# A change to a kernel

A Trainium2 kernel in raw Bass. Each change is traced through the code before it is run; then its result is given, and at the end why.

## The inputs

From the reference program:

~~~python
kernel_name = 'mk_seq_preln_d1_jaxref_r4_864439'
_drawn_inputs = setup_inputs
def setup_inputs(seed: int=0):
    np.random.seed(seed)
    _w = jnp.asarray
    def _L0_attn_setup():
        import jax, jax.numpy as jnp
        import numpy as np
        EPS = 1e-08
        def elu_feature_map(x):
            return jax.nn.elu(x) + 1.0
        key = jax.random.key(seed)
        ks = jax.random.split(key, 5)
        B, S, D = (2, 1024, 256)
        scale = 1.0 / np.sqrt(D).astype(np.float32)
        x = jax.random.normal(ks[0], (B, S, D), dtype=jnp.float32)
        Wq = jax.random.normal(ks[1], (D, D), dtype=jnp.float32) * scale
        Wk = jax.random.normal(ks[2], (D, D), dtype=jnp.float32) * scale
        Wv = jax.random.normal(ks[3], (D, D), dtype=jnp.float32) * scale
        Wo = jax.random.normal(ks[4], (D, D), dtype=jnp.float32) * scale
        return {'x': x, 'Wq': Wq, 'Wk': Wk, 'Wv': Wv, 'Wo': Wo}
    _L0_attn_in = _L0_attn_setup()
    def _L0_ffn_setup():
        import jax, jax.numpy as jnp
        import numpy as np
        E, H, I = (8, 256, 128)
        NG, TKG, TOPK = (4, 2, 4)
        SCALE = 2.5
        def _mlp(x, wg, wu, wd):
            return jax.nn.silu(x @ wg) * (x @ wu) @ wd
        key = jax.random.key(seed)
        ks = jax.random.split(key, 8)
        s = 0.02
        return {'hidden_states': jax.random.normal(ks[0], (32, 64, H), jnp.float32), 'gate_w': jax.random.normal(ks[1], (E, H), jnp.float32) * np.float32(np.sqrt(2.0 / H)), 'correction_bias': jnp.zeros((E,), jnp.float32), 'Wg': jax.random.normal(ks[2], (E, H, I), jnp.float32) * s, 'Wu': jax.random.normal(ks[3], (E, H, I), jnp.float32) * s, 'Wd': jax.random.normal(ks[4], (E, I, H), jnp.float32) * s, 'Wg_s': jax.random.normal(ks[5], (H, I), jnp.float32) * s, 'Wu_s': jax.random.normal(ks[6], (H, I), jnp.float32) * s, 'Wd_s': jax.random.normal(ks[7], (I, H), jnp.float32) * s}
    _L0_ffn_in = _L0_ffn_setup()
    _d = {'L0_attn_x': _L0_attn_in['x'], 'L0_attn_Wq': _L0_attn_in['Wq'], 'L0_attn_Wk': _L0_attn_in['Wk'], 'L0_attn_Wv': _L0_attn_in['Wv'], 'L0_attn_Wo': _L0_attn_in['Wo'], 'L0_ffn_gate_w': _L0_ffn_in['gate_w'], 'L0_ffn_correction_bias': _L0_ffn_in['correction_bias'], 'L0_ffn_Wg': _L0_ffn_in['Wg'], 'L0_ffn_Wu': _L0_ffn_in['Wu'], 'L0_ffn_Wd': _L0_ffn_in['Wd'], 'L0_ffn_Wg_s': _L0_ffn_in['Wg_s'], 'L0_ffn_Wu_s': _L0_ffn_in['Wu_s'], 'L0_ffn_Wd_s': _L0_ffn_in['Wd_s']}
    _x0 = _d['L0_attn_x']
    _d['L0_attn_x'] = jax.random.normal(jax.random.fold_in(jax.random.key(seed), 1), (16, 512, 256), dtype=_x0.dtype)
    del _x0
    return _d
def setup_inputs(seed=0):
    import zlib
    import numpy as np
    out = dict(_drawn_inputs(seed))
    spreads = {'L0_ffn_correction_bias': (0.0, 0.8)}
    factors = {'L0_attn_Wq': 4.311,
     'L0_ffn_gate_w': 4.889,
     'L0_ffn_Wg': 3.602,
     'L0_ffn_Wu': 3.56,
     'L0_ffn_Wd': 3.563,
     'L0_ffn_Wg_s': 4.876,
     'L0_ffn_Wu_s': 4.775,
     'L0_ffn_Wd_s': 4.799}
    for name, (base, spread) in spreads.items():
        noise = np.random.default_rng([zlib.crc32(name.encode()), seed]).standard_normal(out[name].shape)
        drawn = base * np.exp(spread * noise) if base else spread * noise
        out[name] = jnp.asarray(drawn.astype(out[name].dtype))
    for name, factor in factors.items():
        out[name] = (out[name] * factor).astype(out[name].dtype)
    return out
~~~

## The kernel

This version passes the check below. Parts that the changes do not touch are left out, as marked.

~~~python
import concourse.bass as bass
from concourse import mybir
from contextlib import ExitStack
import numpy as np
B, S, D = 16, 512, 256
H, DH = 16, 16
E, FF = 8, 128
GROUPS, TOP_GROUPS, TOP_K = 4, 2, 4
ROUTE_SCALE = 2.5
LN_EPS, ATT_EPS, ROUTE_EPS = 1e-5, 1e-8, 1e-20
P = 128
# ... lines 12 to 44 stand in the diff
def linear_attention_moe(nc, x, w_qkvo, w_gate_up, w_down, w_router, bias, consts, out):
    f32, f32r = mybir.dt.float32, mybir.dt.float32r
    ALU, ACT, AX = mybir.AluOpType, mybir.ActivationFunctionType, mybir.AxisListType
    ctx = ExitStack()
    with ctx:
        def sb(name, shape, dt=f32):
            return ctx.enter_context(nc.sbuf_tensor(name, shape, dt))
        def ps(name, shape):
            return ctx.enter_context(nc.psum_tensor(name, shape, f32))
        def sem(name):
            return ctx.enter_context(nc.semaphore(name))
        wa_hi, wa_lo = (sb(f"wa_{n}", [P, KC, 4 * D], f32r) for n in ("hi", "lo"))
        wg_hi, wg_lo = (sb(f"wg_{n}", [P, SLOTS, 2, KC, FF], f32r) for n in ("hi", "lo"))
        wd_hi, wd_lo = (sb(f"wd_{n}", [P, SLOTS, D], f32r) for n in ("hi", "lo"))
        wr_parts = sb("wr_parts", [P, KC, 2, E], f32r)
        wr_raw = sb("wr_raw", [P, KC, E])
        bias_sb = sb("bias_sb", [P, E])
# ... lines 62 to 102 stand in the diff
        w_rec = sb("w_rec", [P, SUBS])
# ... lines 104 to 113 stand in the diff
        x_v = x.rearrange("b (s p) d -> b p s d", p=P)
        out_v = out.rearrange("b (s p) d -> b p s d", p=P)
        staged = [sem(f"staged{i}") for i in range(2)]
# ... lines 117 to 123 stand in the diff
        turn_hi = sem("turn_hi")
        exp_done = sem("exp_done")
        relu_done = sem("relu_done")
# ... lines 127 to 134 stand in the diff
        cw_ready = sem("cw_ready")
        cw_stored = sem("cw_stored")
        cw_loaded = [sem(f"cw_loaded{i}") for i in range(CW)]
        cw_used = sem("cw_used")
# ... lines 139 to 145 left out
        chain_a, chain_e = sem("chain_a"), sem("chain_e")
        def wait(eng, s, value):
            if isinstance(value, int) and value <= 0:
                return
            eng.wait_ge(s, value)
        def wait_filled(eng, b, part):
            eng.wait_ge(filled, USES * b + USE[part] + 1)
        def wait_drained(eng, b, *parts, fill=None):
            need = [0, 0]
            for part in parts:
                n = USE[part]
                need[n % 2] = max(need[n % 2], n // 2 + 1)
            if fill:
                n = USE[fill]
                need[n % 2] = max(need[n % 2], n // 2)
            for j in range(2):
                if need[j] or (fill and USE[fill] % 2 == j):
                    wait(eng, drained[j], USES // 2 * b + need[j])
# ... lines 164 to 169 stand in the diff
                step(SCHEDULE, k * 2 + 1, k, 1)
                step(SCHEDULE, k * 2 + 2, k + 1, 0)
            step(EXPERTS, B - 1, (B - 1) // 2, 1)
        PIECES = []
# ... lines 174 to 181 left out
        for s in range(0, SLOTS, 4):
            n = min(4, SLOTS - s)
            PIECES.append((w_down[:, s * D:(s + n) * D], n * D,
# ... lines 185 to 190 stand in the diff
            def load_x(b):
                sp.dma_start(x_in[:, :, :], x_v[b] if isinstance(b, int) else
                             x_v[bass.ds(b, 1)].rearrange("a p s d -> p (a s) d")).then_inc(x_loaded, 16)
# ... lines 194 to 196 left out
            sp.dma_start(wr_raw[:, :, :], w_router).then_inc(small_in, 16)
            for n, (src, cols, _, _) in enumerate(PIECES):
                if n >= 2:
                    sp.wait_ge(split_lo, n - 1)
# ... lines 201 to 208 stand in the diff
                        load_cw(b, parity, i + CW)
                    elif name == "ln2_stats":
                        wait_drained(sp, a, ("wo", 1))
                        next_x(a)
                    elif name == "weights_turn":
                        wait_drained(sp, a, ("weights_turn", 0))
                        sp.dma_start(cw_dram[pa].rearrange("e (s p) -> (e s) p", p=P), cw_t[:, :])\
                            .then_inc(cw_stored, 16)
                    elif name == "result":
                        sp.wait_ge(y_drained, 2 * b + 2)
                        sp.dma_start(out_v[b] if isinstance(b, int) else
                                     out_v[bass.ds(b, 1)].rearrange("a p s d -> p (a s) d"),
                                     x_mid[parity][:, :, :]).then_inc(out_sent[parity], 16)
            def next_x(a):
                load_x((a + 1) % B)
            def load_cw(b, parity, e):
# ... lines 225 to 227 left out
                sp.dma_start(cw_all[:, e % CW, :], cw_dram[parity, e].partition_broadcast(P))\
                    .then_inc(cw_loaded[e % CW], 16)
            run(step, sp)
            sp.wait_ge(out_sent[0], 16 * (B // 2))
            sp.wait_ge(out_sent[1], 16 * (B // 2))
# ... lines 233 to 243 stand in the diff
                    if e == 0:
                        act.wait_ge(g_drained, 2 * SLOTS * b + 2)
                    else:
                        act.wait_ge(cw_used, E * b + e)
# ... lines 248 to 255 stand in the diff
                        nc.scalar.activation(et[:, i % ET, :], g_bank[2 * i % GB][:, :], ACT.Tanh,
                                             scale=0.5).then_inc(tanh_done, 1)
                    elif name == "split":
# ... lines 259 to 281 stand in the diff
                        nc.scalar.activation(expo[:, n % 2, :], expo[:, n % 2, :], ACT.Exp, scale=-1.0)\
# ... lines 283 to 286 left out
                    elif name == "q_split":
                        wait_drained(act, a, ("q", i))
                        for j in range(2):
                            nc.scalar.activation(q_hi[:, i, j, :], qf[:, i, :], ACT.Copy,
                                                 scale=cst[:, C_EO + j:C_EO + j + 1]).then_inc(q_hi_done, 1)
                    elif name == "k_turn":
                        wait_filled(act, a, part)
# ... lines 294 to 299 stand in the diff
                            .then_inc(expn_done, 1)
                    elif name == "weights_turn":
                        wait_filled(act, a, part)
                        wait(act, cw_stored, 16 * a)
                        nc.scalar.activation(cw_t[:, :], bank_of(part)[0:E * SUBS, 0:P], ACT.Copy)\
                            .then_inc(drained[USE[part] % 2], 1)
# ... lines 306 to 312 stand in the diff
                    if e == 0:
                        return
                    r = (e - 1) % CW
                    pool.wait_ge(cw_loaded[r], 16 * (E // CW * b + (e - 1) // CW + 1))
                    pool.wait_ge(g_drained, 2 * SLOTS * b + 2 * e + 2)
                    nc.gpsimd.tensor_tensor(et[:, e % ET, :], et[:, e % ET, :], cw_all[:, r, :], ALU.mult)\
                        .then_inc(cw_used, 1)
                def h_low(e):
                    pool.wait_ge(h_hi_done, SLOTS * b + e + 1)
                    nc.gpsimd.tensor_tensor(h_lo[:, e % HR, :], et[:, e % ET, :],
                                            h_hi[:, e % HR, :].bitcast(f32), ALU.subtract)\
                        .then_inc(h_lo_done, 1)
                for name, i in parts:
                    if name == "up":
# ... lines 327 to 355 stand in the diff
                    m0, m1, v0, v1 = (stats[:, :, j] for j in (1, 4, 2, 5))
                    nc.vector.tensor_tensor(m_sum[:, :], m0, m1, ALU.add)
                    nc.vector.tensor_tensor(m_dif[:, :], m0, m1, ALU.subtract)
                    link(nc.vector.tensor_tensor(v_sum[:, :], v0, v1, ALU.add))
                    nc.vector.tensor_scalar(mean[:, :], m_sum[:, :], 0.5, None, ALU.mult)
                    nc.vector.scalar_tensor_tensor(m_dif[:, :], m_dif[:, :], 0.25, m_dif[:, :],
                                                   ALU.mult, ALU.mult)
# ... lines 363 to 369 stand in the diff
                                                       rstd[:, s:s + 1], ALU.subtract, ALU.mult)
                    last.then_inc(norm_ready, 1)
                def beaten(values, n, cmp, eq, before, rank):
# ... lines 373 to 376 left out
                    link(nc.vector.tensor_tensor(cmp[:, :, :, 1, :], eq[:, :, :, :],
                                                 before.unsqueeze(1).broadcast_to([P, SUBS, n, n]),
                                                 ALU.mult))
# ... lines 380 to 387 stand in the diff
                                                       g_bank[2 * i % GB][:, :], ALU.add, ALU.mult)\
# ... lines 389 to 395 left out
                    elif name == "result":
                        dve.wait_ge(down_done, SLOTS * b + SLOTS)
                        for j in range(2):
                            xm = x_mid[parity][:, 2 * j:2 * j + 2, :]
# ... lines 400 to 417 stand in the diff
                    elif name in ("k", "q"):
                        n = 2 * i + (name == "q")
                        dve.wait_ge(exp_done, 4 * a + n + 1)
                        dst = kf if name == "k" else qf
# ... lines 422 to 428 left out
                    elif name == "q_split":
                        for j in range(2):
                            dve.wait_ge(q_hi_done, 4 * a + 2 * i + j + 1)
                            nc.vector.scalar_tensor_tensor(q_lo[:, i, j, :], qf[:, i, :],
                                                           cst[:, C_EO + j:C_EO + j + 1],
                                                           q_hi[:, i, j, :].bitcast(f32),
                                                           ALU.mult, ALU.subtract).then_inc(q_lo_done, 1)
# ... lines 436 to 467 stand in the diff
                            wait(dve, out_sent[pa], 16 * half_of(b, half, parity))
                        nc.vector.tensor_tensor(x_mid[pa][:, 2 * i:2 * i + 2, :],
# ... lines 470 to 478 left out
                    elif name == "route":
# ... lines 480 to 497 left out
                        link(nc.vector.reciprocal(w_rec[:, :], w_sum[:, :]))
                        nc.vector.scalar_tensor_tensor(cw[:, :, :].rearrange("p e s -> p s e"), w_sel[:, :, :],
# ... lines 500 to 507 stand in the diff
        @block.tensor
        def _(pe):
# ... lines 510 to 517 left out
            WA, WG, WD = (wa_hi, wa_lo), (wg_hi, wg_lo), (wd_hi, wd_lo)
            AT = (at_hi, at_lo)
            ALL = slice(None)
            def step(parts, b, half, parity):
                a, pa = b + 1, 1 - parity
                XT, XA = (xt_hi[parity], xt_lo[parity]), (xt_hi[pa], xt_lo[pa])
                for name, i in parts:
                    part = (name, i)
                    if name in BANKED:
                        bk = bank_of(part)
# ... lines 528 to 534 stand in the diff
                        for kc in range(KC):
                            last = product(g_bank[n % GB][:, :], cols(WG, ALL, i, n % 2, kc, ALL),
                                           cols(XT, ALL, kc, ALL), kc == 0, kc == KC - 1)
                        last.then_inc(g_filled, 1)
                    elif name == "down":
# ... lines 540 to 544 left out
                        for s in range(SUBS):
                            last = product(y_bank[s // 2][:, s % 2, :],
                                           (h_hi[:, i % HR, s * P:(s + 1) * P], h_lo[:, i % HR, s * P:(s + 1) * P]),
# ... lines 548 to 561 stand in the diff
                                                       norm[:, s, (i % 2) * P:(i % 2 + 1) * P], ident)
                        last.then_inc(filled, 1)
                    elif name in ("v", "wo"):
                        if name == "v":
                            wait_drained(pe, a, ("turn", 0), ("turn", 1), fill=part)
# ... lines 567 to 573 stand in the diff
                            for kc in range(KC):
                                last = product(bk[:, j * D:(j + 1) * D], cols(AT, ALL, kc, slice(s * P, (s + 1) * P)),
# ... lines 576 to 584 left out
                    elif name == "k_turn":
                        wait_drained(pe, a, ("k", i), fill=part)
                        for c in range(SUBS - 1):
                            last = nc.tensor.transpose(bk[:, c * P:(c + 1) * P], kf[:, i, c * P:(c + 1) * P], ident)
                        last.then_inc(filled, 1)
# ... lines 590 to 597 stand in the diff
                        wait_drained(pe, a, fill=part)
# ... lines 599 to 601 left out
                        for j in range(2):
                            cs = slice((c0 + j) * P, (c0 + j + 1) * P)
                            last = product(bk[:, j * 2 * P:(j + 1) * 2 * P].rearrange("p (h q) -> p h q", h=2),
                                           (k_hi[rows, m, cs], k_lo[rows, m, cs]),
# ... lines 606 to 633 stand in the diff
                            ss = slice(s * P, (s + 1) * P)
                            dst = bk[:, s * 2 * E:(s + 1) * 2 * E]
                            for kc in range(KC):
# ... lines 637 to 639 left out
                                last = nc.tensor.matmul(dst[:, 0:E], XA[1][:, kc, ss], wr_parts[:, kc, 0, :],
                                                        start=False, stop=(kc == KC - 1), skip_group_check=True)
                        last.then_inc(filled, 1)
                    elif name == "weights_turn":
                        wait_drained(pe, a, fill=part)
                        pe.wait_ge(cw_ready, a + 1)
# ... lines 646 to 671 stand in the diff
    from concourse.bass_utils import run_bass_kernel_spmd
    g = {k.removeprefix("L0_"): np.asarray(v) for k, v in inputs.items()}
    qkvo = np.concatenate([g["attn_" + n].T for n in ("Wq", "Wk", "Wv", "Wo")], axis=1)
    gate = np.concatenate([g["ffn_Wg_s"][None], g["ffn_Wg"]])
    up = np.concatenate([g["ffn_Wu_s"][None], g["ffn_Wu"]])
    down = np.concatenate([g["ffn_Wd_s"][None], g["ffn_Wd"]])
# ... lines 678 to 697 left out
~~~

## The check

Each version is built for the chip and then run in the instruction-level simulator with its race detector on. The run must end, and the outputs must be finite and agree with the reference within bounds. A version can fail by a data race, a semaphore race, a deadlock, NaN or inf, wrong values, a read of memory that it has not written, or a refusal by the build. The simulator fills memory that was never written with NaN and refuses most reads of bytes that still belong to an earlier tile.

## Change 1, to the kernel above

~~~diff
--- before.py
+++ after.py
@@ -12,33 +12,49 @@
 SUBS = S // P
 KC = D // P
 MH = P // DH
-VW = DH + 1
+PAIRS = H // 2
 PER_G = E // GROUPS
 SLOTS = E + 1
 ET, HR, CW, SM, GB = 3, 3, 4, 8, 3
-def score_parts(m, half):
-    out = [("state", m * SUBS + c) for c in (2 * half, 2 * half + 1) if c]
-    return out + [("scores", 4 * (2 * m + half) + g) for g in range(4)]
-def value_parts(m, half):
-    return [("values", 2 * m + half)]
+def scores(j, g):
+    return [("scores", 4 * j + g)]
+def values(j, g):
+    return [("values", 4 * j + g)]
+def states(m):
+    return [("state", m * SUBS + c) for c in range(1, SUBS)]
+def scores_and_values(j, between):
+    out = []
+    for g in range(4):
+        out += scores(j, g) + values(j - 1, g)
+        out += between.get(g, [])
+    return out
 SCHEDULE = (
-    [("ln1_stats", 0), ("gate", 0), ("up", 0), ("ln1_apply", 0), ("split", 0), ("gate", 1), ("up", 1),
-     ("turn", 0), ("turn", 1), ("split", 1), ("down", 0), ("gate", 2),
-     ("v", 0), ("k", 0), ("v", 1), ("q", 0), ("k_split", 0), ("up", 2), ("k_turn", 0),
-     ("q_split", 0), ("k", 1), ("split", 2), ("q", 1), ("down", 1), ("k_split", 1), ("q_split", 1), ("k_turn", 1)]
-    + score_parts(0, 0) + [("gate", 3)] + value_parts(0, 0) + [("up", 3)]
-    + score_parts(0, 1) + [("down", 2), ("split", 3)] + value_parts(0, 1) + [("gate", 4)]
-    + score_parts(1, 0) + [("up", 4)] + value_parts(1, 0) + [("split", 4), ("down", 3)]
-    + score_parts(1, 1) + [("gate", 5)] + value_parts(1, 1) + [("up", 5), ("down", 4), ("split", 5), ("gate", 6)]
-    + [("turn", 2), ("turn", 3), ("up", 6), ("down", 5), ("wo", 0), ("wo", 1), ("split", 6), ("ln2_stats", 0),
-       ("gate", 7), ("up", 7), ("ln2_apply", 0), ("split", 7), ("down", 6),
-       ("turn", 4), ("turn", 5), ("gate", 8), ("router", 0), ("up", 8), ("route", 0), ("split", 8),
-       ("down", 7), ("down", 8), ("weights_turn", 0), ("result", 0)]
+    [("gate", 0), ("up", 0), ("turn", 0), ("turn", 1), ("split", 0), ("gate", 1),
+     ("k", 0), ("q", 0), ("up", 1), ("k", 1), ("q", 1), ("k_split", 0), ("q_split", 0), ("split", 1),
+     ("down", 0), ("v", 0), ("v", 1), ("k_split", 1), ("q_split", 1), ("gate", 2),
+     ("k_turn", 0), ("k_turn", 1), ("cum", 0), ("cum", 1), ("up", 2)]
+    + states(0) + scores(0, 0) + scores(0, 1) + [("split", 2), ("down", 1)] + scores(0, 2) + scores(0, 3)
+    + [("gate", 3)]
+    + scores_and_values(1, {1: [("den_turn", 0)], 2: [("up", 3)], 3: [("den_turn", 1)]})
+    + [("inter", 0), ("split", 3), ("down", 2)] + states(1)
+    + scores(2, 0) + scores(2, 1) + [("gate", 4)]
+    + scores(2, 2) + values(1, 0) + values(1, 1) + scores(2, 3) + values(1, 2) + values(1, 3)
+    + [("inter", 1), ("up", 4), ("down", 3), ("split", 4)]
+    + scores_and_values(3, {0: [("spread", 0)], 1: [("gate", 5)], 3: [("up", 5)]})
+    + [("inter", 2), ("split", 5), ("down", 4)]
+    + values(3, 0) + values(3, 1) + values(3, 2) + values(3, 3)
+    + [("inter", 3), ("gate", 6), ("spread", 1), ("up", 6), ("split", 6), ("down", 5),
+       ("wo", 0), ("wo", 1), ("ln2_stats", 0),
+       ("gate", 7), ("up", 7), ("ln2_apply", 0), ("down", 6), ("split", 7),
+       ("turn", 2), ("turn", 3), ("ln1_stats", 0), ("ln1_apply", 0), ("gate", 8), ("router", 0), ("up", 8),
+       ("route", 0), ("down", 7), ("split", 8), ("down", 8), ("weights_turn", 0), ("result", 0)]
 )
 EXPERT_PARTS = ("gate", "up", "split", "down", "result")
+FIRST_NORM = [("ln1_stats", 0), ("ln1_apply", 0)]
 ATTENTION = [x for x in SCHEDULE if x[0] not in EXPERT_PARTS]
 EXPERTS = [x for x in SCHEDULE if x[0] in EXPERT_PARTS]
-BANKED = ("turn", "v", "k", "q", "k_turn", "state", "scores", "wo", "router", "weights_turn")
+BANKED = ("turn", "v", "k", "q", "k_turn", "state", "scores", "den_turn", "spread", "wo", "router",
+          "weights_turn")
 USE = {x: n for n, x in enumerate(x for x in SCHEDULE if x[0] in BANKED)}
 USES = len(USE)
 assert USES % 2 == 0
@@ -62,41 +78,46 @@
         cst = sb("cst", [P, CONST_COLS])
         ident = cst[:, C_IDENT:C_IDENT + P]
         causal = cst[:, C_CAUSAL:C_CAUSAL + P]
-        block_mask = cst[:, C_BLOCK:C_BLOCK + MH * VW]
+        block_mask = cst[:, C_BLOCK:C_BLOCK + P]
+        one = cst[:, C_ONE:C_ONE + 1]
         before_e = cst[:, C_TIE_E:C_TIE_E + E * E].rearrange("p (a b) -> p a b", a=E)
         before_g = cst[:, C_TIE_G:C_TIE_G + GROUPS * GROUPS].rearrange("p (a b) -> p a b", a=GROUPS)
         power = cst[:, C_POW:C_POW + SUBS]
         x_in = sb("x_in", [P, SUBS, D])
         x_mid = [sb(f"x_mid{i}", [P, SUBS, D]) for i in range(2)]
-        norm = sb("norm", [P, SUBS, D])
+        norm1 = sb("norm1", [P, SUBS, D])
         at_hi, at_lo = (sb(f"at_{n}", [P, KC, S], f32r) for n in ("hi", "lo"))
+        num_t = sb("num_t", [P, KC, S])
+        norm2 = num_t[:, :, :].rearrange("p k (a d) -> p (k a) d", d=D)
         xt_hi, xt_lo = ([sb(f"xt_{n}{i}", [P, KC, S], f32r) for i in range(2)] for n in ("hi", "lo"))
         kf, qf = sb("kf", [P, KC, S]), sb("qf", [P, KC, S])
         expo = sb("expo", [P, 2, S])
         k_hi, k_lo = (sb(f"k_{n}", [P, KC, S], f32r) for n in ("hi", "lo"))
         q_hi, q_lo = (sb(f"q_{n}", [P, KC, 2, S], f32r) for n in ("hi", "lo"))
         k_tok = sb("k_tok", [P, KC, SUBS - 1, P])
-        v_aug = sb("v_aug", [P, SUBS, H, VW])
+        v_win = sb("v_win", [P, SUBS, PAIRS, 3, DH])
         scores = sb("scores", [P, SM, 4, P])
-        stage = scores[:, :, :, :].rearrange("p (a s) h q -> p a (s h q)", a=2)
-        st = sb("st", [P, 2, MH * VW])
-        st_new = sb("st_new", [P, MH * VW])
-        den = sb("den", [P, 2, MH])
-        rden = sb("rden", [P, 2, MH])
+        st = sb("st", [P, SUBS - 1, P])
+        st_new = sb("st_new", [P, P])
+        den = sb("den", [P, SUBS, MH])
+        rden = sb("rden", [P, KC, SUBS, MH])
         stats = sb("stats", [P, SUBS, 6])
         m_sum, m_dif, v_sum, mean = (sb(n, [P, SUBS]) for n in ("m_sum", "m_dif", "v_sum", "mean"))
         veps = sb("veps", [P, SUBS])
         rstd = sb("rstd", [P, SUBS])
+        spare = num_t[:, :, :].rearrange("p k n -> p (k n)")
+        def compared(at, n):
+            c, q = at + SUBS * n * 2 * n, SUBS * n * n
+            return (spare[:, at:c].rearrange("p (s a t b) -> p s a t b", s=SUBS, a=n, t=2),
+                    spare[:, c:c + q].rearrange("p (s a b) -> p s a b", s=SUBS, a=n))
+        e_cmp, e_eq = compared(0, E)
+        g_cmp, g_eq = compared(3 * SUBS * E * E, GROUPS)
         logit = sb("logit", [P, SUBS, E])
         sig = sb("sig", [P, SUBS, E])
         sig_c = sb("sig_c", [P, SUBS, E])
         g_sum = sb("g_sum", [P, SUBS, GROUPS])
-        g_cmp = sb("g_cmp", [P, SUBS, GROUPS, 2, GROUPS])
-        g_eq = sb("g_eq", [P, SUBS, GROUPS, GROUPS])
         g_rank = sb("g_rank", [P, SUBS, GROUPS])
         choice = sb("choice", [P, SUBS, E])
-        e_cmp = sb("e_cmp", [P, SUBS, E, 2, E])
-        e_eq = sb("e_eq", [P, SUBS, E, E])
         e_rank = sb("e_rank", [P, SUBS, E])
         w_sel = sb("w_sel", [P, SUBS, E])
         w_sum = sb("w_sum", [P, SUBS])
@@ -104,10 +125,11 @@
         cw = sb("cw", [P, E, SUBS])
         cw_t = sb("cw_t", [E * SUBS, P])
         cw_all = sb("cw_all", [P, CW, S])
+        stage = cw_all[:, :, :].rearrange("p (a s) n -> p a (s n)", a=2)
         et = sb("et", [P, ET, S])
         h_hi, h_lo = (sb(f"h_{n}", [P, HR, S], f32r) for n in ("hi", "lo"))
         bank = [ps(f"bank{i}", [P, S]) for i in range(2)]
-        o_bank = ps("o_bank", [P, 2, MH * VW])
+        o_bank = ps("o_bank", [P, S])
         g_bank = [ps(f"g_bank{i}", [P, S]) for i in range(GB)]
         y_bank = [ps(f"y_bank{i}", [P, 2, D]) for i in range(2)]
         cw_dram = nc.dram_tensor("cw_dram", [2, E, S], f32, kind="Internal").ap()
@@ -117,7 +139,7 @@
         small_in = sem("small_in")
         split_hi = sem("split_hi")
         split_lo = sem("split_lo")
-        ones_set = sem("ones_set")
+        zeros_set = sem("zeros_set")
         x_loaded = sem("x_loaded")
         filled = sem("filled")
         drained = [sem(f"drained{i}") for i in range(2)]
@@ -127,8 +149,13 @@
         k_hi_done, k_lo_done = sem("k_hi_done"), sem("k_lo_done")
         q_hi_done, q_lo_done = sem("q_hi_done"), sem("q_lo_done")
         state_done = sem("state_done")
+        values_done = sem("values_done")
         o_filled = sem("o_filled")
-        heads_done = sem("heads_done")
+        num_done = sem("num_done")
+        cum_done = sem("cum_done")
+        qk_done = sem("qk_done")
+        rden_done = sem("rden_done")
+        att_hi_done, att_lo_done = sem("att_hi_done"), sem("att_lo_done")
         var_ready, rstd_ready = sem("var_ready"), sem("rstd_ready")
         norm_ready = sem("norm_ready")
         expn_done = sem("expn_done")
@@ -164,6 +191,7 @@
         def bank_of(part):
             return bank[USE[part] % 2]
         def run(step, eng):
+            step(FIRST_NORM, -2, -1, 0)
             step(ATTENTION, -1, -1, 1)
             step(SCHEDULE, 0, 0, 0)
             with eng.Fori(0, (B - 2) // 2) as k:
@@ -185,6 +213,10 @@
                            wd_hi[:, s:s + n].rearrange("p s n -> p (s n)"),
                            wd_lo[:, s:s + n].rearrange("p s n -> p (s n)")))
         NP = len(PIECES)
+        SPLIT_EVERY = 4
+        def piece_after(parts, t):
+            n = KC + t // SPLIT_EVERY
+            return n if parts is ATTENTION and t % SPLIT_EVERY == 0 and n <= NP else None
         block = ctx.enter_context(nc.Block())
         @block.sync
         def _(sp):
@@ -201,8 +233,10 @@
                 sp.dma_start(stage[:, n % 2, 0:cols], src).then_inc(staged[n % 2], 16)
             def step(parts, b, half, parity):
                 a, pa = b + 1, 1 - parity
-                if parts is not ATTENTION:
-                    for e in range(4):
+                if parts is EXPERTS or parts is SCHEDULE:
+                    if isinstance(b, int) and b == 0:
+                        sp.wait_ge(split_lo, NP)
+                    for e in range(CW):
                         load_cw(b, parity, e)
                 for name, i in parts:
                     if name == "down" and i < E - CW:
@@ -233,11 +267,16 @@
             sp.wait_ge(x_loaded, 16 * (B + 1))
         @block.scalar
         def _(act):
-            for n, (_, cols, hi, _) in enumerate(PIECES):
-                act.wait_ge(staged[n % 2], 16 * (n // 2 + 1))
-                nc.scalar.activation(hi, stage[:, n % 2, 0:cols], ACT.Copy).then_inc(split_hi, 1)
-            act.wait_ge(small_in, 48)
-            nc.scalar.activation(wr_parts[:, :, 0, :], wr_raw[:, :, :], ACT.Copy).then_inc(split_hi, 1)
+            def weights_high(n):
+                if n < NP:
+                    _, cols, hi, _ = PIECES[n]
+                    act.wait_ge(staged[n % 2], 16 * (n // 2 + 1))
+                    nc.scalar.activation(hi, stage[:, n % 2, 0:cols], ACT.Copy).then_inc(split_hi, 1)
+                else:
+                    act.wait_ge(small_in, 48)
+                    nc.scalar.activation(wr_parts[:, :, 0, :], wr_raw[:, :, :], ACT.Copy).then_inc(split_hi, 1)
+            for n in range(KC):
+                weights_high(n)
             def step(parts, b, half, parity):
                 a, pa = b + 1, 1 - parity
                 def h_high(e):
@@ -248,8 +287,10 @@
                     wait(act, down_done, SLOTS * b + e - HR + 1)
                     nc.scalar.activation(h_hi[:, e % HR, :], et[:, e % ET, :], ACT.Copy)\
                         .then_inc(h_hi_done, 1)
-                for name, i in parts:
+                for t, (name, i) in enumerate(parts):
                     part = (name, i)
+                    if piece_after(parts, t) is not None:
+                        weights_high(piece_after(parts, t))
                     if name == "gate":
                         act.wait_ge(g_filled, 2 * SLOTS * b + 2 * i + 1)
                         wait(act, h_lo_done, SLOTS * b + i - ET + 1)
@@ -259,23 +300,22 @@
                         h_high(i)
                     elif name == "turn":
                         wait_filled(act, a, part)
-                        dst = at_hi if i < 4 else xt_hi[pa]
+                        dst = at_hi if i < 2 else xt_hi[pa]
                         nc.scalar.activation(dst[:, i % 2, :], bank_of(part)[:, :], ACT.Copy)\
                             .then_inc(turn_hi, 1)
                     elif name == "v":
                         if i == 0:
-                            act.wait_ge(ones_set, 1)
+                            act.wait_ge(zeros_set, 1)
                         wait_filled(act, a, part)
-                        nc.scalar.activation(v_aug[:, 2 * i:2 * i + 2, :, 0:DH],
-                                             bank_of(part)[:, :].rearrange("p (s h d) -> p s h d", s=2, h=H),
+                        nc.scalar.activation(v_win[:, 2 * i:2 * i + 2, :, 0:3:2, :]
+                                             .rearrange("p s g t d -> p (s g) t d"),
+                                             bank_of(part)[:, :].rearrange("p (g t d) -> p g t d", t=2, d=DH),
                                              ACT.Copy).then_inc(drained[USE[part] % 2], 1)
                     elif name in ("k", "q"):
                         n = 2 * i + (name == "q")
                         wait_filled(act, a, part)
-                        if n >= 2:
+                        if i > 0:
                             wait_drained(act, a, (name, i - 1))
-                        else:
-                            wait(act, drained[USE[(name, 1)] % 2], USES // 2 * (a - 1) + USE[(name, 1)] // 2 + 1)
                         nc.scalar.activation(expo[:, n % 2, :], bank_of(part)[:, :], ACT.Relu, scale=-1.0)\
                             .then_inc(relu_done, 1)
                         act.wait_ge(relu_done, 4 * a + n + 1)
@@ -294,6 +334,12 @@
                         nc.scalar.activation(k_tok[:, i, :, :].rearrange("p c d -> p (c d)"),
                                              bank_of(part)[:, 0:(SUBS - 1) * P], ACT.Copy)\
                             .then_inc(drained[USE[part] % 2], 1)
+                    elif name == "inter" and i % 2 == 1:
+                        act.wait_ge(o_filled, 2 * a + i // 2 + 1)
+                        nc.scalar.activation(num_t[:, i // 2, :], o_bank[:, :], ACT.Copy).then_inc(num_done, 1)
+                    elif name == "spread":
+                        wait_drained(act, a, part)
+                        nc.scalar.activation(at_hi[:, i, :], num_t[:, i, :], ACT.Copy).then_inc(att_hi_done, 1)
                     elif name == "route":
                         wait_drained(act, a, ("router", 0))
                         nc.scalar.activation(sig[:, :, :], logit[:, :, :], ACT.Exp, scale=-1.0)\
@@ -306,7 +352,7 @@
             run(step, act)
         @block.gpsimd
         def _(pool):
-            nc.gpsimd.memset(v_aug[:, :, :, DH:VW], 1.0).then_inc(ones_set, 1)
+            nc.gpsimd.memset(v_win[:, :, :, 1, :], 0.0).then_inc(zeros_set, 1)
             def step(parts, b, half, parity):
                 a = b + 1
                 def weigh(e):
@@ -327,29 +373,35 @@
                         weigh(i)
                     elif name == "split":
                         h_low(i)
+                    elif name == "cum":
+                        pool.wait_ge(cum_done, 2 * a + i + 1)
+                        nc.gpsimd.tensor_tensor(expo[:, i, :], expo[:, i, :], qf[:, i, :], ALU.mult)\
+                            .then_inc(qk_done, 1)
                     elif name in ("ln1_apply", "ln2_apply"):
-                        n = 2 * a + (name == "ln2_apply")
-                        pool.wait_ge(var_ready, n + 1)
+                        pool.wait_ge(var_ready, 2 * a + (3 if name == "ln1_apply" else 2))
                         nc.gpsimd.tensor_tensor(rstd[:, :], veps[:, :], power, ALU.pow)\
                             .then_inc(rstd_ready, 1)
             run(step, pool)
         @block.vector
         def _(dve):
-            for n, (_, cols, hi, lo) in enumerate(PIECES):
+            def weights_low(n):
                 dve.wait_ge(split_hi, n + 1)
-                nc.vector.tensor_tensor(lo, stage[:, n % 2, 0:cols], hi.bitcast(f32), ALU.subtract)\
-                    .then_inc(split_lo, 1)
-            dve.wait_ge(split_hi, NP + 1)
-            nc.vector.tensor_tensor(wr_parts[:, :, 1, :], wr_raw[:, :, :],
-                                    wr_parts[:, :, 0, :].bitcast(f32), ALU.subtract).then_inc(split_lo, 1)
+                if n < NP:
+                    _, cols, hi, lo = PIECES[n]
+                    nc.vector.tensor_tensor(lo, stage[:, n % 2, 0:cols], hi.bitcast(f32), ALU.subtract)\
+                        .then_inc(split_lo, 1)
+                else:
+                    nc.vector.tensor_tensor(wr_parts[:, :, 1, :], wr_raw[:, :, :],
+                                            wr_parts[:, :, 0, :].bitcast(f32), ALU.subtract).then_inc(split_lo, 1)
             def step(parts, b, half, parity):
                 a, pa = b + 1, 1 - parity
-                own = [0]
+                own = [0 if parts is FIRST_NORM else CHAIN_A * a + CHAIN_NORM]
                 def link(ins):
                     own[0] += 1
                     ins.then_inc(chain_a, 1)
-                    dve.wait_ge(chain_a, CHAIN_A * a + own[0])
-                def layernorm_stats(src):
+                    dve.wait_ge(chain_a, own[0])
+                def layernorm_stats(src, n):
+                    wait(dve, norm_ready, n - 1)
                     for s in range(SUBS):
                         last = nc.vector.bn_stats(stats[:, s, :], src[:, s, :])
                     link(last)
@@ -363,7 +415,7 @@
                     link(nc.vector.tensor_scalar(v_sum[:, :], v_sum[:, :], 1.0 / D, LN_EPS, ALU.mult, ALU.add))
                     nc.vector.tensor_tensor(veps[:, :], m_dif[:, :], v_sum[:, :], ALU.add)\
                         .then_inc(var_ready, 1)
-                def layernorm_apply(src, n):
+                def layernorm_apply(src, norm, n):
                     dve.wait_ge(rstd_ready, n)
                     for s in range(SUBS):
                         last = nc.vector.tensor_scalar(norm[:, s, :], src[:, s, :], mean[:, s:s + 1],
@@ -380,8 +432,13 @@
                     link(nc.vector.tensor_reduce(rank[:, :, :],
                                                  cmp[:, :, :, :, :].rearrange("p s a t b -> p (s a) (t b)"),
                                                  AX.X, ALU.add))
-                for name, i in parts:
+                if parts is ATTENTION:
+                    for n in range(KC):
+                        weights_low(n)
+                for t, (name, i) in enumerate(parts):
                     part = (name, i)
+                    if piece_after(parts, t) is not None:
+                        weights_low(piece_after(parts, t))
                     if name == "gate":
                         dve.wait_ge(tanh_done, SLOTS * b + i + 1)
                         nc.vector.scalar_tensor_tensor(et[:, i % ET, :], et[:, i % ET, :], 1.0,
@@ -400,18 +457,18 @@
                             nc.vector.tensor_tensor(xm, xm, y_bank[j][:, :, :], ALU.add)\
                                 .then_inc(y_drained, 1)
                     elif name == "ln1_stats":
-                        dve.wait_ge(x_loaded, 16 * a + 16)
-                        layernorm_stats(x_in)
+                        dve.wait_ge(x_loaded, 16 * a + 32)
+                        layernorm_stats(x_in, 2 * a + 3)
                     elif name == "ln1_apply":
-                        layernorm_apply(x_in, 2 * a + 1)
+                        layernorm_apply(x_in, norm1, 2 * a + 3)
                     elif name == "ln2_stats":
                         wait_drained(dve, a, ("wo", 0), ("wo", 1))
-                        layernorm_stats(x_mid[pa])
+                        layernorm_stats(x_mid[pa], 2 * a + 2)
                     elif name == "ln2_apply":
-                        layernorm_apply(x_mid[pa], 2 * a + 2)
+                        layernorm_apply(x_mid[pa], norm2, 2 * a + 2)
                     elif name == "turn":
-                        dve.wait_ge(turn_hi, 6 * a + i + 1)
-                        dst, hi = (at_lo, at_hi) if i < 4 else (xt_lo[pa], xt_hi[pa])
+                        dve.wait_ge(turn_hi, 4 * a + i + 1)
+                        dst, hi = (at_lo, at_hi) if i < 2 else (xt_lo[pa], xt_hi[pa])
                         nc.vector.tensor_tensor(dst[:, i % 2, :], bank_of(part)[:, :],
                                                 hi[:, i % 2, :].bitcast(f32), ALU.subtract)\
                             .then_inc(drained[USE[part] % 2], 1)
@@ -436,32 +493,43 @@
                     elif name == "state":
                         c = i % SUBS
                         wait_filled(dve, a, part)
-                        dst = st[:, 1, :] if c == 1 else st_new[:, :]
+                        dst = st[:, 0, :] if c == 1 else st_new[:, :]
                         if c > 1:
                             wait(dve, state_done, 4 * a + 2 * (i // SUBS) + c - 2)
-                        nc.vector.tensor_tensor(dst, bank_of(part)[:, 0:MH * VW], block_mask, ALU.mult)\
+                        nc.vector.tensor_tensor(dst, bank_of(part)[:, 0:P], block_mask, ALU.mult)\
                             .then_inc(drained[USE[part] % 2], 1)
                         if c > 1:
                             wait_drained(dve, a, part)
-                            nc.vector.tensor_tensor(st[:, c % 2, :], st[:, (c - 1) % 2, :], st_new[:, :],
+                            nc.vector.tensor_tensor(st[:, c - 1, :], st[:, c - 2, :], st_new[:, :],
                                                     ALU.add).then_inc(state_done, 1)
+                    elif name == "cum":
+                        wait_drained(dve, a, ("k", 1), ("q", 1))
+                        nc.vector.tensor_tensor_scan(expo[:, i, :], one.broadcast_to([P, S]), kf[:, i, :], 0.0,
+                                                     ALU.mult, ALU.add).then_inc(cum_done, 1)
                     elif name == "scores":
                         wait_filled(dve, a, part)
-                        wait(dve, o_filled, 4 * a + (i - SM) // 4 + 1)
+                        wait(dve, values_done, 16 * a + i - SM + 1)
                         nc.vector.tensor_tensor(scores[:, i % SM, :, :],
                                                 bank_of(part)[:, :].rearrange("p (h q) -> p h q", h=4),
                                                 causal.unsqueeze(1).broadcast_to([P, 4, P]), ALU.mult)\
                             .then_inc(drained[USE[part] % 2], 1)
-                    elif name == "values":
-                        m, c = i // 2, 2 * (i % 2)
-                        o = o_bank[:, :, :].rearrange("p c (h d) -> p c h d", h=MH)
-                        dve.wait_ge(o_filled, 4 * a + i + 1)
-                        link(nc.vector.tensor_scalar(den[:, :, :], o[:, :, :, DH], ATT_EPS, None, ALU.add))
-                        link(nc.vector.reciprocal(rden[:, :, :], den[:, :, :]))
-                        nc.vector.tensor_tensor(
-                            norm[:, c:c + 2, m * P:(m + 1) * P].rearrange("p c (h d) -> p c h d", h=MH),
-                            o[:, :, :, 0:DH], rden[:, :, :].unsqueeze(3).broadcast_to([P, 2, MH, DH]),
-                            ALU.mult).then_inc(heads_done, 1)
+                    elif name == "den_turn":
+                        wait_filled(dve, a, part)
+                        nc.vector.tensor_reduce(den[:, :, :].rearrange("p s h -> p (s h)"),
+                                                bank_of(part)[:, :].rearrange("p (a d) -> p a d", d=DH),
+                                                AX.X, ALU.add).then_inc(drained[USE[part] % 2], 1)
+                        wait_drained(dve, a, part)
+                        link(nc.vector.tensor_scalar(den[:, :, :], den[:, :, :], ATT_EPS, None, ALU.add))
+                        nc.vector.reciprocal(rden[:, i, :, :], den[:, :, :]).then_inc(rden_done, 1)
+                        dve.wait_ge(rden_done, 2 * a + i + 1)
+                    elif name == "spread":
+                        wait_filled(dve, a, part)
+                        dve.wait_ge(num_done, 2 * a + i + 1)
+                        nc.vector.tensor_tensor(num_t[:, i, :], num_t[:, i, :], bank_of(part)[:, :], ALU.mult)\
+                            .then_inc(drained[USE[part] % 2], 1)
+                        dve.wait_ge(att_hi_done, 2 * a + i + 1)
+                        nc.vector.tensor_tensor(at_lo[:, i, :], num_t[:, i, :], at_hi[:, i, :].bitcast(f32),
+                                                ALU.subtract).then_inc(att_lo_done, 1)
                     elif name == "wo":
                         wait_filled(dve, a, part)
                         if i == 0:
@@ -500,8 +568,8 @@
                                                        ROUTE_SCALE,
                                                        w_rec[:, :].unsqueeze(2).broadcast_to([P, SUBS, E]),
                                                        ALU.mult, ALU.mult).then_inc(cw_ready, 1)
-                if parts is not EXPERTS:
-                    assert own[0] == CHAIN_A, own[0]
+                if isinstance(a, int) and "route" in dict(parts):
+                    assert own[0] == CHAIN_A * (a + 1) + CHAIN_NORM
             def half_of(b, half, parity):
                 return half + 1 if parity == 1 else half
             run(step, dve)
@@ -528,7 +596,7 @@
                     if name in ("gate", "up"):
                         n = 2 * i + (name == "up")
                         if i == 0 and name == "gate":
-                            wait_drained(pe, b, ("turn", 5))
+                            wait_drained(pe, b, ("turn", 3))
                         wait(pe, g_drained, 2 * SLOTS * b + n - GB + 1)
                         if isinstance(b, int) and b == 0:
                             pe.wait_ge(split_lo, KC + i // 2 + 1)
@@ -548,14 +616,11 @@
                                            cols(WD, ALL, i, ALL), i == 0 and s % 2 == 0, i == SLOTS - 1, shared=True)
                         last.then_inc(down_done, 1)
                     elif name == "turn":
-                        if i == 0:
-                            if isinstance(a, int) and a == 0:
-                                pe.wait_ge(small_in, 48)
-                            pe.wait_ge(norm_ready, 2 * a + 1)
-                        elif i in (2, 3):
-                            pe.wait_ge(heads_done, 4 * a + 4)
-                        elif i == 4:
-                            pe.wait_ge(norm_ready, 2 * a + 2)
+                        norm = norm1 if i < 2 else norm2
+                        if isinstance(a, int) and a == 0 and i == 0:
+                            pe.wait_ge(small_in, 48)
+                        if i % 2 == 0:
+                            pe.wait_ge(norm_ready, 2 * a + i // 2 + 1)
                         wait_drained(pe, a, fill=part)
                         for s in range(SUBS):
                             last = nc.tensor.transpose(bk[:, s * P:(s + 1) * P],
@@ -567,7 +632,8 @@
                             if isinstance(a, int) and a == 0:
                                 pe.wait_ge(split_lo, KC)
                         else:
-                            wait_drained(pe, a, ("turn", 2), ("turn", 3), fill=part)
+                            wait_drained(pe, a, fill=part)
+                            pe.wait_ge(att_lo_done, 2 * a + 2)
                         w0 = 2 * D if name == "v" else 3 * D
                         for j in range(2):
                             s = 2 * i + j
@@ -590,8 +656,8 @@
                     elif name == "state":
                         m, c = i // SUBS, i % SUBS
                         wait_drained(pe, a, ("k_turn", m), ("v", (c - 1) // 2), fill=part)
-                        nc.tensor.matmul(bk[:, 0:MH * VW], k_tok[:, m, c - 1, :],
-                                         v_aug[:, c - 1, m * MH:(m + 1) * MH, :].rearrange("p h d -> p (h d)"),
+                        nc.tensor.matmul(bk[:, 0:P].rearrange("p (g t d) -> p g t d", t=2, d=DH),
+                                         k_tok[:, m, c - 1, :], v_win[:, c - 1, m * 4:(m + 1) * 4, 0:3:2, :],
                                          start=True, stop=True).then_inc(filled, 1)
                     elif name == "scores":
                         m, c0, g = i // 8, 2 * (i // 4 % 2), i % 4
@@ -606,28 +672,47 @@
                                            (q_hi[rows, m, :, cs], q_lo[rows, m, :, cs]), True, True)
                         last.then_inc(filled, 1)
                     elif name == "values":
+                        j, g = i // 4, i % 4
+                        m = j // 2
+                        wait_drained(pe, a, ("scores", i), ("v", j % 2))
+                        if j % 2 == 0:
+                            wait(pe, num_done, 2 * a + m)
+                        for c in (2 * (j % 2), 2 * (j % 2) + 1):
+                            for h in range(2):
+                                last = nc.tensor.matmul(
+                                    o_bank[32 * g:32 * g + 32, c * P:(c + 1) * P],
+                                    v_win[:, c, 4 * m + g, h:h + 2, :].rearrange("p t d -> p (t d)"),
+                                    scores[:, i % SM, 2 * (c % 2) + h, :],
+                                    start=(c == 0 and h == 0), stop=False, skip_group_check=True)
+                        last.then_inc(values_done, 1)
+                    elif name == "inter":
                         m = i // 2
-                        wait(pe, heads_done, 4 * a + i)
-                        for c in (2 * (i % 2), 2 * (i % 2) + 1):
-                            r = c % 2
+                        for c in ((1,), (2, 3))[i % 2]:
                             if c == 1:
                                 wait_drained(pe, a, ("state", m * SUBS + 1))
-                            elif c > 1:
+                            else:
                                 pe.wait_ge(state_done, 4 * a + 2 * m + c - 1)
-                            if c:
-                                nc.tensor.matmul(o_bank[:, r, :], qf[:, m, c * P:(c + 1) * P], st[:, c % 2, :],
-                                                 start=(r == 0), stop=False, skip_group_check=True)
-                            for h in range(MH):
-                                n = 4 * i + h // 2
-                                if r == 0 and h % 2 == 0:
-                                    wait_drained(pe, a, ("scores", n), ("v", c // 2))
-                                last = nc.tensor.matmul(o_bank[:, r, h * VW:(h + 1) * VW],
-                                                        scores[:, n % SM, 2 * r + h % 2, :],
-                                                        v_aug[:, c, m * MH + h, :], start=(c == 0 and h == 0),
-                                                        stop=True, skip_group_check=True)
-                        last.then_inc(o_filled, 1)
+                            last = nc.tensor.matmul(o_bank[:, c * P:(c + 1) * P], st[:, c - 1, :],
+                                                    qf[:, m, c * P:(c + 1) * P], start=False, stop=True,
+                                                    skip_group_check=True)
+                        if i % 2 == 1:
+                            last.then_inc(o_filled, 1)
+                    elif name == "den_turn":
+                        wait_drained(pe, a, fill=part)
+                        pe.wait_ge(qk_done, 2 * a + i + 1)
+                        for s in range(SUBS):
+                            last = nc.tensor.transpose(bk[:, s * P:(s + 1) * P], expo[:, i, s * P:(s + 1) * P], ident)
+                        last.then_inc(filled, 1)
+                    elif name == "spread":
+                        wait_drained(pe, a, fill=part)
+                        pe.wait_ge(rden_done, 2 * a + i + 1)
+                        for s in range(SUBS):
+                            last = nc.tensor.transpose(bk[:, s * P:(s + 1) * P],
+                                                       rden[:, i, s, :].unsqueeze(2).broadcast_to([P, MH, DH]),
+                                                       ident)
+                        last.then_inc(filled, 1)
                     elif name == "router":
-                        wait_drained(pe, a, ("turn", 4), ("turn", 5), fill=part)
+                        wait_drained(pe, a, ("turn", 2), ("turn", 3), fill=part)
                         if isinstance(a, int) and a == 0:
                             pe.wait_ge(split_lo, NP + 1)
                         for s in range(SUBS):
@@ -646,26 +731,29 @@
                         nc.tensor.transpose(bk[0:E * SUBS, 0:P], cw[:, :, :].rearrange("p e s -> p (e s)"), ident)\
                             .then_inc(filled, 1)
             run(step, pe)
-CHAIN_A = 30
+CHAIN_NORM = 3
+CHAIN_A = 2 * CHAIN_NORM + 2 + 16
 C_IDENT = 0
 C_CAUSAL = C_IDENT + P
 C_BLOCK = C_CAUSAL + P
-C_EO = C_BLOCK + MH * VW
+C_EO = C_BLOCK + P
 C_TIE_E = C_EO + 2
 C_TIE_G = C_TIE_E + E * E
 C_POW = C_TIE_G + GROUPS * GROUPS
-CONST_COLS = C_POW + SUBS
+C_ONE = C_POW + SUBS
+CONST_COLS = C_ONE + 1
 def constants():
     c = np.zeros((P, CONST_COLS), np.float32)
     p = np.arange(P)
     c[:, C_IDENT:C_IDENT + P] = np.eye(P)
     c[:, C_CAUSAL:C_CAUSAL + P] = p[None, :] >= p[:, None]
-    c[:, C_BLOCK:C_BLOCK + MH * VW] = (p[:, None] // DH) == (np.arange(MH * VW)[None, :] // VW)
+    c[:, C_BLOCK:C_BLOCK + P] = (p[:, None] // DH) == (p[None, :] // DH)
     c[:, C_EO] = (p // DH) % 2 == 0
     c[:, C_EO + 1] = (p // DH) % 2 == 1
     for at, n in ((C_TIE_E, E), (C_TIE_G, GROUPS)):
         c[:, at:at + n * n] = (np.arange(n)[None, :] < np.arange(n)[:, None]).reshape(-1)
     c[:, C_POW:C_POW + SUBS] = -0.5
+    c[:, C_ONE] = 1.0
     return c
 def kernel(**inputs):
     import concourse.bacc as bacc
~~~

### Trace

1. Diff inventory.
- SCHEDULE is rebuilt: `values` runs one block behind `scores`, and `cum`, `den_turn`, `inter`, `spread` are new. `ln1` moves to the end of a step, with a `FIRST_NORM` prologue.
- Buffers: `v_win` replaces `v_aug`; `norm1`, `norm2`, `e_cmp` and `g_cmp` change homes (the last three on `num_t`); `stage` moves onto `cw_all`. `st` becomes `[P, SUBS - 1, P]`, `o_bank` `[P, S]`, `rden` `[P, KC, SUBS, MH]`.
- Semaphores: `values_done`, `num_done`, `cum_done`, `qk_done`, `rden_done`, `att_hi_done`, `att_lo_done` are added and `heads_done` goes.
- Weight splits are spread over ATTENTION by `piece_after`; sync waits `split_lo, NP` at b=0.
- Engine bodies, `CHAIN_A`, `C_BLOCK` and `C_ONE` change to match.

2. Staging. Each half of `stage` holds 4*512/2 = 1024 floats. A `w_down` piece is 4*256 = 1024 and fits. The lines of the other pieces are left out; the gate wait `KC + i // 2 + 1` points to two slots of 512 each, also 1024. That gives NP = 2 + 5 + 3 = 10, so `piece_after` needs t = 0, 4, ..., 32, and ATTENTION is longer than 33 parts. Piece n is split by ACT, then by DVE at the same t, and sync stages n after `split_lo` n-1. Up to its last split, neither engine waits for a sync action that comes after staging. The first `load_cw` follows `split_lo` 10, which closes the overlap with `cw_all`.

3. Norm counters. FIRST_NORM has a = -1: x_loaded 16, var_ready 1, rstd_ready 1, norm_ready 1. At a=0, `turn 0` waits 1, ln2 gives 2, and `turn 2` waits 2. Then ln1 waits x_loaded 32, issued by `next_x(0)`, and gives 3. At a=15, x_loaded 272 = 16*17 matches the sync tail. Chain: 3 in FIRST_NORM, then 3+3+2*2+16 = 26 links, it seems, against `CHAIN_A` = 6+2+16 = 24. Is that a build assertion?

4. Correction to step 3: `den_turn` has one `link`, on its tensor_scalar; the reciprocal uses `rden_done`. So the count is 6+2+16 = 24, with 16 for route as in the old 30 = 6+8+16. `assert own[0] == CHAIN_A * (a + 1) + CHAIN_NORM` holds.

5. Denominator. The scan forms an inclusive sum of `kf[:, i, :]` in `expo`, with ones from `C_ONE`. GpSimd multiplies by `qf` after `cum_done`. PE transposes after `qk_done`, and DVE reduces 16 columns per head into `den` (4*8 = 32). Could ACT's Relu of a+1 overwrite `expo` too early? It first waits `filled` for k 0 of a+1, which follows both `den_turn` transposes in PE order. This closes.

6. Values. `h:h+2` picks (v0, zeros) or (zeros, v1), giving 32 outputs at quadrant g. `start=(c == 0 and h == 0)` clears only that quadrant of the bank, as the Trainium skill's PSUM page has it, so columns of c=1, 2, 3 are first overwritten and then added to. `inter` adds with start=False over all four quadrants, after the values of the same columns. Block j=2 overwrites the bank after `num_done` 2a+1, incremented by ACT's copy. GpSimd's zeros are guarded by `zeros_set` before ACT's v copy, and PE waits for v drained.

7. Score slots. `scores` i waits values_done 16a+i-7. Scores 8 needs value 0, and scores 12 needs value 4; both stand earlier in PE order. No cycle arises.

8. State contents over the real order. The writes are `dst = st[:, 0, :] if c == 1 else st_new[:, :]` and `st[:, c - 1, :] = st[:, c - 2, :] + st_new`. The index carries c only, not m. The read is `st[:, c - 1, :]` in `inter`, with `m = i // 2`. Does every read of m=0 precede states(1)? In schedule order:
- states(0) writes st[0], st[1], st[2] for m=0; state_done becomes 4a+2.
- `inter 0` (m=0, c=1) reads st[0], correctly.
- states(1) writes st[0], st[1], st[2] for m=1; state_done becomes 4a+4.
- scores 8, 9, 10, values 4, 5, scores 11, values 6, 7.
- `inter 1` (m=0, c=2 and 3) reads st[1] and st[2].
`inter 1` waits state_done 4a+1 and 4a+2, both lower bounds already passed. It multiplies `qf[:, 0, ...]` by the state of m=1. No wait in the DVE `state` branch holds the overwrite until `inter 1`.

9. Is that a race or a fixed wrong read? PE's fill of scores 10 waits for the bank's previous use, scores 8, to be drained by DVE. DVE issued the m=1 adds before that drain, and its queue is strict FIFO by the Trainium skill's PSUM page. PE reaches `inter 1` after scores 10. The overwrite is therefore ordered before the read: always the wrong state, with no unordered pair. `inter 2` and `inter 3` read m=1 states, correctly.

10. Size. For heads 0 to 7, queries 256 to 511, the whole contribution of chunks 0 to c-1 uses keys and values of heads 8 to 15, while `rden` belongs to heads 0 to 7. That is most of the numerator there. The error goes through Wo into `x_mid`, then the router, where top-k choices can flip. It occurs for every a from 0 to 15, and stays finite because the denominator is positive.

11. Aliases on `num_t`. DVE's `spread` uses it, then ln2_apply writes `norm2`, then route writes comparisons: 512+256+128+64 = 960 of 1024 floats. PE's transposes of `norm2` finish before turn 3 drains. ACT's next `num_t` copy follows PE work that waited `cw_ready`. These close. `at_hi` is rewritten by `spread` after v, k and q matmuls, through `filled`.

12. k now precedes v. The PE waits of k and q stand in left-out lines, so whether k 0 waits for `turn 1` drained cannot be read. `wa_lo` itself is covered where turn drains are awaited: DVE issues `weights_low(0)` and `(1)` before the turn subtraction.

13. Weighing. The certain fault is the reuse of `st` by states(1) before `inter 1`, ordered and finite, hence wrong values. A race on `at_lo` at k 0 is only possible, depending on unseen lines. Counters, space and the other aliases hold. The forecast is a run that ends without a hang and disagrees with the reference.

Verdict before the run: it gives wrong values (chance of passing: 4 in 100).

### Result

The version was refused by the build.

~~~text
AssertionError: matmul: the stationary operand (lhsT) lowers to [[64, 128], [1, 8], [0, 16]], which must be a [K, M] pattern with exactly one free dimension (got 3 dims including the partition dim); slice or rearrange lhsT so its free dims merge (the compiler back end: "RHS AP can only have one free dimension")
  line 576, in linear_attention_moe: @block.tensor
  line 733, in _: run(step, pe)
  line 195, in run: step(ATTENTION, -1, -1, 1)
  line 710, in step: last = nc.tensor.transpose(bk[:, s * P:(s + 1) * P],
~~~

## Trying a fix

The message refuses `lhsT` `[[64, 128], [1, 8], [0, 16]]`: row step 64 is `rden`'s 2*4*8 floats, 8 is `MH`, and the zero step over 16 comes from `broadcast_to([P, MH, DH])` in the new `spread` transpose. Steps 1 and 0 cannot merge. This repair stores 128 repeated values per chunk. Widening `rden` costs 960 floats per partition, and the printed buffers nearly fill SBUF. `expo[:, i, :]` is free once `den_turn` is filled, so the reciprocal goes there. Behind this, `states(1)` overwrites `st` before `inter 1` (steps 8 and 9); it moves after that read. `k 0` now precedes `v 0`, whose printed wait covered both turns; its own lines are left out, so a missing wait is only likely, and a printed-line guard supplies it.

~~~diff
--- before.py
+++ after.py
@@ -37,8 +37,8 @@
     + [("gate", 3)]
     + scores_and_values(1, {1: [("den_turn", 0)], 2: [("up", 3)], 3: [("den_turn", 1)]})
-    + [("inter", 0), ("split", 3), ("down", 2)] + states(1)
+    + [("inter", 0), ("split", 3), ("down", 2)]
     + scores(2, 0) + scores(2, 1) + [("gate", 4)]
     + scores(2, 2) + values(1, 0) + values(1, 1) + scores(2, 3) + values(1, 2) + values(1, 3)
-    + [("inter", 1), ("up", 4), ("down", 3), ("split", 4)]
+    + [("inter", 1), ("up", 4), ("down", 3), ("split", 4)] + states(1)
     + scores_and_values(3, {0: [("spread", 0)], 1: [("gate", 5)], 3: [("up", 5)]})
     + [("inter", 2), ("split", 5), ("down", 4)]
@@ -101,5 +101,4 @@
         st_new = sb("st_new", [P, P])
         den = sb("den", [P, SUBS, MH])
-        rden = sb("rden", [P, KC, SUBS, MH])
         stats = sb("stats", [P, SUBS, 6])
         m_sum, m_dif, v_sum, mean = (sb(n, [P, SUBS]) for n in ("m_sum", "m_dif", "v_sum", "mean"))
@@ -521,5 +520,7 @@
                         wait_drained(dve, a, part)
                         link(nc.vector.tensor_scalar(den[:, :, :], den[:, :, :], ATT_EPS, None, ALU.add))
-                        nc.vector.reciprocal(rden[:, i, :, :], den[:, :, :]).then_inc(rden_done, 1)
+                        nc.vector.reciprocal(expo[:, i, :].rearrange("p (a d) -> p a d", d=DH),
+                                             den[:, :, :].rearrange("p s h -> p (s h)").unsqueeze(2)
+                                             .broadcast_to([P, SUBS * MH, DH])).then_inc(rden_done, 1)
                         dve.wait_ge(rden_done, 2 * a + i + 1)
                     elif name == "spread":
@@ -592,4 +593,6 @@
                 for name, i in parts:
                     part = (name, i)
+                    if part == ("k", 0):
+                        wait_drained(pe, a, ("turn", 0), ("turn", 1))
                     if name in BANKED:
                         bk = bank_of(part)
@@ -709,5 +712,5 @@
                         for s in range(SUBS):
                             last = nc.tensor.transpose(bk[:, s * P:(s + 1) * P],
-                                                       rden[:, i, s, :].unsqueeze(2).broadcast_to([P, MH, DH]),
+                                                       expo[:, i, s * P:(s + 1) * P],
                                                        ident)
                         last.then_inc(filled, 1)
~~~

Each `spread` transpose now takes 128 adjacent floats. `filled` orders the expo overwrite after `den_turn`, `rden_done` orders it before `spread`, and the next Relu waits for `k 0`, later in PE order. No buffer grows. Moving three state uses shifts bank parity, but waits derive it from `USE`; `inter 1` still needs two state adds, and `inter 2` follows `states(1)`. The remaining risks are the reciprocal's zero-step input and waits in left-out lines. A pass is likely. Chance of passing: 77 in 100.

The patched version failed with a data race.

~~~text
RaceCondition: Single-core race (core 0)
READ(cst) without proper synchronization with prior op WRITE(cst) that updates small_in to 16, but this READ only waited on small_in >= 0. The prior op is SDMA packets on HWDGE queue of SP (qSPDynamicHW) engines 0,1,2,3,4,5,6,7,8,9,10,11,12,13,14,15 (#1 on engine 0).
Prior Instruction I-53 :  SP DMACopy out=[dt.float32@cst_set:[[471, 128], [1, 471]]] in=[dt.float32@in_consts_set:[[471, 128], [1, 471]]] queue=qSPDynamicHW mode=Copy oob_is_err=True cce_op=AluOpType.bypass single_packet=False ant_dge_precooked=True  update:S[small_in]+=16
Current Instruction I-977 :  PL TensorTensor wait:S[var_ready]>=1 out=[dt.float32@rstd_set:[[4, 128], [1, 4]]] in=[dt.float32@veps_set:[[4, 128], [1, 4]], dt.float32@cst_set+466:[[471, 128], [1, 4]]] op=AluOpType.pow  update:S[rstd_ready]++1
~~~

### A second try, on top of the first

The first try's fault is gone: the build now succeeds, and a race that it hid shows. Pool instruction I-977, the `pow`, reads `cst` at offset 466, which is `C_POW` (128*3 + 2 + 64 + 16), having waited only for `var_ready` 1. I-53, the DMA that writes `cst`, raises `small_in`, and nothing joins the two. Before the change DVE passed `split_hi` NP + 1, which ACT raises after `small_in` 48, before any statistics. The new `step(FIRST_NORM, -2, -1, 0)` now raises `var_ready` before any weight piece. Pool is therefore given its own wait for `small_in` 48, since only the full count of three loads shows that all of them landed. The other printed readers of `cst` follow PE's wait at `turn 0`, through `filled`.

~~~diff
--- before.py
+++ after.py
@@ -353,4 +353,5 @@
         def _(pool):
             nc.gpsimd.memset(v_win[:, :, :, 1, :], 0.0).then_inc(zeros_set, 1)
+            pool.wait_ge(small_in, 48)
             def step(parts, b, half, parity):
                 a = b + 1
~~~

The wait orders the `cst` load before every Pool `pow`. It follows the memset, so `zeros_set` is still raised, and it cannot deadlock, because the small loads wait for no engine. PE and ACT already use the same count of 48. The run stopped at the first norm, so the moved `states(1)`, the reciprocal into `expo`, the alias of `stage` on `cw_all` and the numerics are still untested. The printed order supports each of them. Chance of passing: 80 in 100.

The patched version passed the check.

The pass confirms the small_in wait together with the earlier hunks on the check's inputs; the patched version was not run on a chip. The patch cures the refusal and the `cst` race. The move of `states(1)` and the `k 0` guard were not tested alone, and the guard rests on left-out lines, so it may add order that was already there. The small loads' freedom from waits also rests partly on left-out lines. The separate `rden` buffer is given up, and every new part of the schedule remains.

## Why change 1 failed

The rule that decides the refusal comes from the build's assertion: a stationary operand has the partition dimension and exactly one free dimension. Two free dimensions with counts above 1 merge only if the outer step equals the inner step times the inner count. The broadcast over 16 columns gives 0*16 = 0, while the outer step here is 1. Before the change no transpose was printed with a broadcast operand; DVE applied `rden` through `unsqueeze(3).broadcast_to`, as an input of an elementwise multiply.

The race has another rule. DVE's weight splits once stood before the first norm, and their wait for `split_hi` NP + 1, which ACT raised after `small_in` 48, carried the constants' load into `var_ready`; `FIRST_NORM` took that away.

On a chip. The build refuses this version, so no program exists and nothing reaches a chip.

The trace in hindsight. No step tested the new transpose operand. Step 11 covered only the effects of `spread` on `num_t` and `at_hi`, and step 6 used `h:h+2` without lowering the slice, which does merge into 32 columns. Legal shapes were assumed, so step 13's forecast of a run that ends was false.

Steps 8 to 10 found a second fault by code reading: `states(1)` overwrites `st[:, 1, :]` and `st[:, 2, :]` before `inter 1`. It was never run, since the first try already moved `states(1)` behind that read, as the patched version has it.

Step 3 counted the norm semaphores but missed `power`, which GpSimd reads from `cst`. The first try's run showed that race. Step 12 left open whether `k 0` waits for `turn 1`; the patched version waits for it in a printed line, so the runs do not settle what the left-out lines hold.

To carry over. When a change feeds a new view to a transpose or a matmul's stationary side, lower it to step and count pairs and check that the free dimensions merge into one; a `broadcast_to` over an inner dimension behind a dimension of step 1 does not. When it moves work ahead of a prologue, list the constants that the work reads and find which wait still covers their load.
